# A change to a kernel

A Trainium2 kernel in raw Bass. Each change is traced through the code before it is run; then its result is given, and at the end why.

## The inputs

From the reference program:

~~~python
kernel_name = 'mk_recurrent_d2_jaxref_r4_1934f0'
~~~

The reference program's inputs, by name, type and shape:

~~~text
L0_attn_x: float32 [8, 512, 256]
L0_attn_w_qkv: float32 [768, 256]
L0_attn_w_out: float32 [256, 256]
L0_ffn_w_gate: int32 [768, 256]
L0_ffn_w_up: int32 [768, 256]
L0_ffn_w_down: int32 [256, 768]
L1_attn_in_proj_w: float32 [256, 768]
L1_attn_in_proj_b: float32 [768]
L1_attn_short_w: float32 [256, 1, 3]
L1_attn_short_b: float32 [256]
L1_attn_fw1: float32 [1, 64]
L1_attn_fb1: float32 [64]
L1_attn_fw2: float32 [64, 128]
L1_attn_fb2: float32 [128]
L1_attn_fw3: float32 [128, 512]
L1_attn_fb3: float32 [512]
L1_attn_out_w: float32 [256, 256]
L1_attn_out_b: float32 [256]
L1_ffn_wg1: float32 [256, 64]
L1_ffn_bg1: float32 [64]
L1_ffn_wg2: float32 [64, 40]
L1_ffn_bg2: float32 [40]
L1_ffn_We: float32 [20, 256, 256]
L1_ffn_be: float32 [20, 256]
~~~

## The kernel

This version passes the check below. Parts that the changes do not touch are left out, as marked.

~~~python
import math
import numpy as np
import concourse.bass as bass
from concourse import mybir
from contextlib import ExitStack
F32 = mybir.dt.float32
F32R = mybir.dt.float32r
F16 = mybir.dt.float16
I32 = mybir.dt.int32
U32 = mybir.dt.uint32
ALU = mybir.AluOpType
ACT = mybir.ActivationFunctionType
AX = mybir.AxisListType
P = 128
B, T, C = 8, 512, 256
NT = T // P
CC = C // P
NH, HD = 16, 16
NG, GH = 4, 4
SCALE = 1.0 / math.sqrt(HD)
FF = 768
NF = FF // P
# ... lines 23 to 29 stand in the diff
CAP = B * T
# ... lines 31 to 33 left out
HI, LO = 0, 1
# ... lines 35 to 41 stand in the diff
    if isinstance(value, int) and value <= 0:
        return
    eng.wait_ge(sem, value)
def program(nc, x, wqkvT, woutT, wguT, wdT, wg1, bg1, wg2, bg2, winT, bin_, short, wo2, bo2, fw1, fb1, fw2, fb2,
            fw3, fb3, We, be, ident_c, ramp_c, pos_c, dft_c, idft_c, out):
    x1_rows = nc.dram_tensor("x1_rows", (B, T, C), F32, kind="Internal").ap()
    xn2T_parts = nc.dram_tensor("xn2T_parts", (B, P, 2, CC, T), F32, kind="Internal").ap()
    qk_parts = nc.dram_tensor("qk_parts", (2, 2, P, 2, T), F32, kind="Internal").ap()
# ... lines 50 to 52 left out
    with ctx:
        sem = lambda name: ctx.enter_context(nc.semaphore(name))
        cursor = [-(-nc.sbuf_base // 32) * 32]
        def size(shape, dt):
            n = 2 if dt == F16 else 4
            for s in shape[1:]:
                n *= s
            return -(-n // 32) * 32
        def keep(name, shape, dt=F32):
            off = cursor[0]
            cursor[0] += size(shape, dt)
            return nc.alloc_sbuf_tensor_at(name, shape, dt, offset=off)
# ... lines 65 to 70 left out
        def at(name, shape, offset, dt=F32):
            return nc.alloc_sbuf_tensor_at(name, shape, dt, offset=offset)
        ident = keep("ident", [P, P])
# ... lines 74 to 76 left out
        nothing = keep("nothing", [P, C])
# ... lines 78 to 88 left out
        cnt = keep("cnt", [P, NT, NE], F16)
        xn2 = keep("xn2", [P, NT, C])
# ... lines 91 to 98 stand in the diff
        xin = keep("xin", [P, NT, C])
# ... lines 100 to 104 left out
        Wd = keep("Wd", [P, NF, C], F32R)
# ... lines 106 to 113 stand in the diff
        xres = keep("xres", [P, NT, C])
        (qhl, khl), e1 = share(("qhl", [P, 2, 2, T], F32R), ("khl", [P, 2, 2, T], F32R))
        (OT, On), e2 = share(("OT", [P, NG, T], F32), ("On", [P, NT, C], F32))
        cursor[0] = max(e1, e2)
        xn2T_at = cursor[0]
        (xn2T,), _ = share(("xn2T", [P, 2, CC, T], F32R))
        (OnT,), _ = share(("OnT", [P, CC, T], F32))
# ... lines 121 to 137 left out
        rinv = keep("rinv", [P, NT, NH])
        idle_p = keep("idle_p", [P, NH])
        idle_v = keep("idle_v", [P, 2])
# ... lines 141 to 147 stand in the diff
        early_at = cursor[0]
        mrow = keep("mrow", [2 * GH * NT, P])
        stats = keep("stats", [P, NT, 6])
        wes_at = cursor[0]
        (PT,), e1 = share(("PT", [P, 2, GH, 1280], F32))
        (sil, h32, h), e2 = share(("sil", [P, 2, T], F32), ("h32", [P, 2, T], F32), ("h", [P, NF, 2, T], F32R))
        assert 4 * T * (4 + 2 * FIRST_HALF) <= 4 * GH * 1280
        (st_qkv, st_gu, st_d, st_g1), e3 = share(
            ("st_qkv", [P, CC, 3 * C], F32), ("st_gu", [P, CC, 2 * FF], I32),
            ("st_d", [P, NF, C], I32), ("st_g1", [P, CC, P], F32))
        cursor[0] = max(e1, e2, e3)
        assert cursor[0] <= nc.sbuf_usable_end
        idle32 = at("idle32", [P, T], e3, F32R)
        idle16 = at("idle16", [P, T], e3 + size([P, T], F32), F16)
        assert e3 + size([P, T], F32) + size([P, T], F16) <= max(e1, e2)
        cursor[0] = Wqkv_at
        fw1s = keep("fw1s", [1, 64]); posr = keep("posr", [1, T]); fb1c = keep("fb1c", [64, 1])
        fw2s = keep("fw2s", [64, P]); fb2c = keep("fb2c", [P, 1]); fw3s = keep("fw3s", [P, C])
        fb3b = keep("fb3b", [P, C]); st_f = keep("st_f", [P, 2, FQ]); h1s = keep("h1s", [64, T])
        assert cursor[0] <= xin_at
        HN = at("HN", [P, 2, 2, C], Wqkv_at)
        tmp = at("tmp", [P, 4, 2 * C], Wqkv_at + size([P, 2, 2, C], F32))
        h2s = at("h2s", [P, T], xin_at)
        cursor[0] = xin_at + size([P, T], F32)
# ... lines 172 to 176 left out
        cursor[0] = xn_at
        spread = keep("spread", [P, 2, NBLK])
        col = keep("col", [P, 4])
# ... lines 180 to 185 left out
        cursor[0] = xnT_at
# ... lines 187 to 190 left out
        cursor[0] = qs_at
# ... lines 192 to 215 left out
        cursor[0] = early_at
# ... lines 217 to 219 left out
        cursor[0] = early_at + size(mrow.shape, F32)
# ... lines 221 to 224 left out
        cursor[0] = onehot_at
# ... lines 226 to 237 left out
        PS = ctx.enter_context(nc.psum_tensor("PS", [P, 8, T], F32))
        def f(ap):
            return ap.bitcast(F32)
# ... lines 241 to 250 left out
        m_in = sem("m_in"); r_pool = sem("r_pool"); r_dve = sem("r_dve"); r_ps = sem("r_ps"); r_tab = sem("r_tab")
# ... lines 252 to 466 left out
        def pe_turn(pe, b):
# ... lines 468 to 475 left out
            else:
# ... lines 477 to 484 stand in the diff
        names = """x_in ln_var ln_std ln_done tx xnT_hi xnT_lo qk_ps qk_hi qk_lo v_ps v_sb
            gu_ps silu_sb h32_sb h_hi h_lo h_lo_last down_ps g_sb ln2_var ln2_std ln2_done cnt counted counts_in ranked sent t2 xn2T_hi xn2T_lo hg_ps hg_sb
# ... lines 487 to 516 stand in the diff
        def route_step(dve, b, n, ins, wait=True):
# ... lines 518 to 520 left out
        def ranks(dve, b, bank, part):
            if part == 0:
# ... lines 523 to 529 left out
                dve.tensor_tensor(next_row[:, :], next_row[:, :], PS[:, bank, NE * NT:NE * NT + NE], ALU.add
                                  ).then_inc(S["counts_in"], 1)
            if part == 1:
                for k in range(TOPK):
                    route_step(dve, b, 15 + k, dve.tensor_reduce(
                        out=posf[:, :, k], in_=onehot[:, k, :, :], op=ALU.add, axis=AX.X), wait=k > 0)
# ... lines 536 to 540 left out
        COUNT_BANK = (1, 3)
# ... lines 542 to 545 left out
        def attention_sync(sp):
# ... lines 547 to 549 left out
            def spill(b, pieces=range(4)):
# ... lines 551 to 553 left out
                for m, (src, n) in [(m, ((qhl, 0), (khl, 1))[m % 2]) for m in pieces]:
                    sp.wait_ge(S["qk_lo"], 4 * b + m + 1)
                    sp.dma_start(qk_parts[n, m // 2], f(src[:, m // 2, :, :])).then_inc(S["spilt"][m // 2], 16)
            def stack(b, g):
                if g == 0:
                    sp.wait_ge(S["spilt"][0], 32 * (b + 1))
# ... lines 560 to 574 stand in the diff
                             ).then_inc(S["x1_out"], 16)
# ... lines 576 to 578 left out
            def load_res(b):
# ... lines 580 to 586 stand in the diff
            def load_filter():
                sp.wait_ge(S["qk_ps"], 4 * B)
                sp.wait_ge(S["v_ps"], 2 * B)
                for dst, src in ((fw1s[:, :], fw1), (posr[:, :], pos_c), (fb1c[:, :], fb1), (fw2s[:, :], fw2),
# ... lines 591 to 593 left out
                    sp.dma_start(dst, src).then_inc(m_in, 16)
            def load_convolution():
                sp.wait_ge(S["st_ps"], 48 * B)
# ... lines 597 to 627 left out
                    clear_spare()
            def load_weights():
                sp.dma_start(st_qkv[:, :, :], wqkvT.rearrange("(c p) n -> p c n", p=P)).then_inc(qkv_in, 16)
                sp.dma_start(ident[:, :], ident_c).then_inc(ident_in, 16)
                sp.dma_start(st_gu[:, :, :], wguT.rearrange("(c p) n -> p c n", p=P)).then_inc(gu_in, 16)
                sp.dma_start(st_d[:, :, :], wdT.rearrange("(c p) n -> p c n", p=P)).then_inc(d_in, 16)
                sp.dma_start(st_g1[:, :, :], wg1.rearrange("(c p) n -> p c n", p=P)).then_inc(g1_in, 16)
                sp.dma_start(Wout[:, :, :], woutT.rearrange("(c p) n -> p c n", p=P)).then_inc(rest_in, 16)
                sp.dma_start(Wg2[:, :], wg2).then_inc(rest_in, 16)
                sp.dma_start(bg1c[:, :], bg1).then_inc(rest_in, 16)
                sp.dma_start(bg2b[:, :], bg2.partition_broadcast(P)).then_inc(rest_in, 16)
                sp.dma_start(ramp[:, :], ramp_c.partition_broadcast(P)).then_inc(rest_in, 16)
                sp.dma_start(tile_col[:, :], ramp_c.rearrange("o p -> p o")).then_inc(rest_in, 16)
            load_x(0)
            load_weights()
            load_x(1)
# ... lines 644 to 654 stand in the diff
            sequence(B - 2, ahead=False)
# ... lines 656 to 679 left out
        def attention_tensor(pe):
# ... lines 681 to 725 left out
            def project_v(b, tiles):
                for t in tiles:
                    if t == 0:
                        at_least(pe, S["exped"], 48 * b)
                    if t == 2:
                        at_least(pe, S["ot_sb"], NG * b)
                    last = split_products(PS[:, 6 + t // 2, C * (t % 2):C * (t % 2) + C],
                                          lambda i, c: xnT[:, i, c, P * t:P * t + P],
                                          lambda j, c: Wqkv[:, j, c, 2 * C:3 * C])
                    if t % 2:
                        last.then_inc(S["v_ps"], 1)
            def gate_up(b, tiles, halves=range(2)):
                for i in tiles:
                    bank = BANK[i]
                    gate_first = halves[0] == 0
                    if not gate_first:
                        assert i < 2
                    elif i == 0:
                        at_least(pe, S["maxed"], NU * NG * b)
                        pe.wait_ge(S["xnT_hi"], b + 1)
                        pe.wait_ge(S["xnT_lo"], b + 1)
                    elif i == 1:
                        at_least(pe, S["mrow_sb"], NG * b)
                        if isinstance(b, int) and b == 0:
                            pe.wait_ge(S["qk_lo"], 4)
                    elif i == 2:
                        at_least(pe, S["exped"], 48 * b)
                    elif i == 3:
                        pe.wait_ge(S["v_sb"], 2 * (b + 1))
                    elif i >= 4:
                        pe.wait_ge(S["h32_sb"], NF * b + i - 1)
                    for half in halves:
                        o = FF * half + P * i
                        last = split_products(PS[:, bank + half, :],
                                              lambda i_, c: Wgu[:, c, o:o + P],
                                              lambda j, c: xnT[:, j, c, :], pairs=((HI, HI), (HI, LO)))
                        last.then_inc(S["gu_ps"], 1)
            def down(b, first):
# ... lines 764 to 767 left out
                for n in range(2):
                    if n == 1 and not first:
                        route_transposes(b - 1)
                    for i in range(NF):
# ... lines 772 to 777 left out
                        for t in (2 * n, 2 * n + 1):
                            for part in (HI, LO):
                                ins = pe.matmul(PS[:, n, C * (t % 2):C * (t % 2) + C],
# ... lines 781 to 783 left out
                                                skip_group_check=True)
# ... lines 785 to 808 left out
            def counts(b, bank):
                pe.wait_ge(S["cnt"], b + 1)
                of = lambda t, n: cnt[:, t:t + n, :].rearrange("p t e -> p (t e)")
                pe.matmul(PS[:, bank, 0:NE * NT], before[:, :], of(0, NT), start=True, stop=False, skip_group_check=True)
                for t in range(1, NT + 1):
                    last = pe.matmul(PS[:, bank, NE * t:NE * NT + NE], ones16[:, :], of(0, NT + 1 - t),
                                     start=False, stop=t == NT, skip_group_check=True)
                last.then_inc(S["counted"], 1)
# ... lines 817 to 830 left out
            def filter_spectrum(half, part):
                if half == 0 and part == 0:
                    pe.wait_ge(S["mrow_sb"], NG * B)
                    pe.wait_ge(f_lo, 1)
                    pe.wait_ge(t_lo, 1)
                transform_part(pe, v2, SPECTRUM_BANK[half, part], half, part, f_ps)
            def unit(b, g, u):
                slot = slot_of(g, u)
                if u == 0:
                    pe.wait_ge(S["stack_in"][g], STACKED * (b + 1))
                if g == 0 and u == 0:
                    at_least(pe, S["xn2T_lo"], b)
                elif g == 0 and u == 1:
                    pe.wait_ge(S["xnT_lo"], up_to(b + 2))
                    pe.wait_ge(S["h32_sb"], NF * (b + 1))
                elif g == 1 and u == 0:
                    pe.wait_ge(S["qk_lo"], 4 * up_to(b + 2))
                    pe.wait_ge(S["g_sb"], 2 * (b + 1))
                    if isinstance(b, int) and b == B - 1:
                        pe.wait_ge(f_cf, 1)
                elif u == 0:
                    pe.wait_ge(S["maxed"], NU * (NG * b + g))
                elif u == 1:
# ... lines 854 to 891 stand in the diff
                    if g == 0:
                        at_least(pe, S["lg_in"], b)
                    pe.wait_ge(S["exped"], 48 * b + 12 * (g + 1))
                    pe.wait_ge(S["masked"], 16 * b + 4 * (g + 1))
                for kt in tiles:
                    for j in range(GH):
                        last = pe.matmul(PS[32 * j:32 * j + 32, 7, P * kt:T], V[:, kt, GH * g + j, :],
                                         PT[:, g % 2, j, COL[kt]:COL[kt] + T - P * kt],
# ... lines 900 to 940 stand in the diff
# ... lines 941 to 965 left out
            def sequence(b, first=False, last=False):
                gate_up(b, range(EARLY, NF))
                if not last:
                    transposed_x(b + 1)
                if first:
# ... lines 971 to 978 stand in the diff
                unit(b, 0, 1)
                for u in range(2, NU):
                    if not last and u < NU - 1:
# ... lines 982 to 1056 left out
        def attention_scalar(act):
# ... lines 1058 to 1061 left out
            def split_qk(b):
                for m in range(4):
# ... lines 1064 to 1067 left out
                    dst = khl if m % 2 else qhl
# ... lines 1069 to 1077 left out
            def silu_of_gate(b, i):
                act.wait_ge(S["gu_ps"], 2 * NF * b + 2 * i + 1)
                if i == 0:
                    at_least(act, S["pv"], NG * b - 1)
                if i == FIRST_HALF:
                    at_least(act, S["pv"], NG * b)
                if i >= 2:
                    act.wait_ge(S["h32_sb"], NF * b + i - 1)
                act.activation(sil[:, i % 2, :], PS[:, BANK[i], :], ACT.Silu, scale=QSCALE
                               ).then_inc(S["silu_sb"], 1)
            def hidden(b, i):
# ... lines 1089 to 1091 left out
                act.activation(h[:, i, HI, :], h32[:, i % 2, :], ACT.Copy).then_inc(S["h_hi"], 1)
            def gate_of_output(b, first, last):
                if not last:
                    split_x(b + 1)
                for n in range(2):
# ... lines 1097 to 1101 left out
                    act.activation(G[:, 2 * n:2 * n + 2, :].rearrange("p t e -> p (t e)"), PS[:, n, :],
                                   ACT.Silu, scale=QSCALE).then_inc(S["g_sb"], 1)
            def split_x1(b):
                act.wait_ge(S["t2"], b + 1)
                act.wait_ge(S["op"], 2 * (b + 1))
                act.activation(xn2T[:, HI, :, :], PS[:, 2:4, :], ACT.Copy).then_inc(S["xn2T_hi"], 1)
            def route_hidden(b):
                act.wait_ge(S["hg_ps"], b + 1)
                act.activation(hgT[:, :], PS[:, 7, :], ACT.Gelu, bias=bg1c[:, 0:1]).then_inc(S["hg_sb"], 1)
# ... lines 1111 to 1127 stand in the diff
                    for half in S["spilt"]:
# ... lines 1129 to 1147 stand in the diff
                act.wait_ge(f_ps, 2)
                act.activation(h2s[:, :], PS[:, 1, :], ACT.Gelu, bias=fb2c[:, 0:1]).then_inc(f_sb, 1)
            def filter_high():
                act.wait_ge(f_cf, 1)
                act.activation(v2[:, HI, :, :], Zf[:, :, :], ACT.Copy).then_inc(f_hi, 1)
            def spectrum_imaginary(half):
                act.wait_ge(f_ps, 5 + 2 * half)
                act.activation(HB[:, half, :, :].rearrange("p a c -> p (a c)"), PS[:, SPECTRUM_BANK[half, 1], :],
                               ACT.Copy).then_inc(h_sb, 1)
            def spectrum_real(half):
                act.wait_ge(f_ps, 4 + 2 * half)
                for dst in (HA, HN):
                    act.activation(dst[:, half, :, :].rearrange("p a c -> p (a c)"),
                                   PS[:, SPECTRUM_BANK[half, 0], :], ACT.Copy).then_inc(h_sb, 1)
# ... lines 1162 to 1166 left out
            def sequence(b, first=False, last=False):
# ... lines 1168 to 1187 left out
                if last:
                    act.wait_ge(U["win_in"], 16 * 3)
                    act.activation(Win[:, HI, :, :], st_win[:, :, :], ACT.Copy).then_inc(t_hi, 1)
                    spectrum_imaginary(0)
                split_output(b)
# ... lines 1193 to 1206 stand in the diff
                    act.wait_ge(qkv_lo, 1)
                if i == 2:
                    act.wait_ge(v_ones, 1)
                    keep_v(0)
                    act.wait_ge(d_in, 16)
                    act.activation(Wd[:, :, :], st_d[:, :, :], ACT.Copy).then_inc(d_sb, 1)
                    act.wait_ge(d_sb, 1)
                silu_of_gate(0, i)
# ... lines 1215 to 1222 stand in the diff
            with act.Fori(1, B - 1) as b:
# ... lines 1224 to 1237 left out
        def attention_vector(dve):
            NORM_X = (xin, stats, mv, veps, rstd, xn, "ln_var", "ln_std", "ln_done")
            NORM_X1 = (xres, stats2, mv2, veps2, rstd2, xn2, "ln2_var", "ln2_std", "ln2_done")
            def norm_stats(b, norm):
                src, st, _, _, _, _, var_sem, _, _ = norm
# ... lines 1243 to 1249 left out
            def norm_variance(b, norm):
                _, st, m_, ve, _, _, var_sem, _, _ = norm
# ... lines 1252 to 1258 left out
            def norm_rows(b, norm):
                src, _, m_, _, rs, dst, _, std_sem, done_sem = norm
# ... lines 1261 to 1274 left out
            def split_qk(b, tiles):
                for m in tiles:
                    dve.wait_ge(S["qk_hi"], 4 * b + m + 1)
                    dst = khl if m % 2 else qhl
# ... lines 1279 to 1302 left out
            def route_choice(b, part):
# ... lines 1304 to 1322 left out
                if part == 3:
                    for k in range(TOPK):
                        route_step(dve, b, 10 + k, dve.tensor_tensor(
                            onehot[:, k, :, :], ramp[:, 0:NE].unsqueeze(1).to_broadcast([P, NT, NE]),
                            chf[:, :, k].unsqueeze(2).to_broadcast([P, NT, NE]), ALU.is_equal), wait=k > 0)
                    dve.tensor_tensor(cnt[:, :, :], onehot[:, 0, :, :], onehot[:, 1, :, :], ALU.add
# ... lines 1329 to 1354 stand in the diff
                for n in range(2):
                    made_ = dve.tensor_tensor(Zf[:, 2 * n:2 * n + 2, :],
                                              PS[:, n, :].rearrange("p (t c) -> p t c", t=2),
                                              fb3b[:, :].unsqueeze(1).to_broadcast([P, 2, C]), ALU.add)
# ... lines 1359 to 1399 left out
            def normed_heads(b):
                for qt in range(NT):
# ... lines 1402 to 1405 left out
                    heads = PS[:, qt, :].rearrange("p (h x) -> p h x", x=2 * HD)
# ... lines 1407 to 1485 left out
            def block_tables():
# ... lines 1487 to 1525 left out
                dve.scalar_tensor_tensor(out=more[:, :], in0=per[:, 0, :], scalar=float(P), in1=per[:, 7, :],
                                         op0=ALU.mult, op1=ALU.subtract)
                assert tables + 2 == made[0]
                assert tables == PLAN_STEPS
                dve.wait_ge(r_ps, 1)
# ... lines 1531 to 1543 stand in the diff
                              ).then_inc(qkv_lo, 1)
            split_x(0)
            dve.wait_ge(gu_in, 16)
# ... lines 1547 to 1554 left out
            dve.wait_ge(rest_in, REST)
# ... lines 1556 to 1573 left out
        def attention_gpsimd(pool):
# ... lines 1575 to 1577 left out
            def hidden_low(b, i):
                pool.wait_ge(S["h_hi"], NF * b + i + 1)
                pool.tensor_tensor(h[:, i, LO, :], h32[:, i % 2, :], f(h[:, i, HI, :]), ALU.subtract
                                   ).then_inc(S["h_lo"], 1)
            def masks(b, ahead):
# ... lines 1583 to 1590 stand in the diff
                        first = p[:, 0:1024].rearrange("p (a k) -> p a k", a=2)[:, :, 0:P]
                        second = p[:, 896:896 + 2 * P].rearrange("p (a k) -> p a k", a=2)
                        for blocks in (first, second):
                            last = pool.affine_select(out=blocks, in_=blocks, compare_op=ALU.is_ge, fill=0.0,
                                                      base=0, pattern=[[0, 2], [1, P]], channel_multiplier=-1)
                        last.then_inc(S["masked"], 1)
            def sequence(b, first=False, last=False, ahead=True):
# ... lines 1598 to 1624 left out
                            send(pool, t, k)
# ... lines 1626 to 1632 stand in the diff
            pool.wait_ge(k_ones, 2)
            power(0, veps, rstd, "ln_var", "ln_std")
            pool.wait_ge(S["ln_done"], NT)
# ... lines 1636 to 1647 stand in the diff
            power(1, veps, rstd, "ln_var", "ln_std")
            sequence(0, first=True)
# ... lines 1650 to 1663 left out
        xb_in = [sem(f"xb_in{h_}") for h_ in range(AHEAD // HALF)]
        yb_out = [sem(f"yb_out{h_}") for h_ in range(2)]
        transposed = sem("e_tr_of")
        NI = NBLK // RING
        POS_PARTS = 8
        def pos_in_blocks(dve, part):
# ... lines 1670 to 1679 left out
            elif part < 7:
# ... lines 1681 to 1684 left out
                else:
                    step(part + 1, dve.tensor_reduce(out=flat(of_row[:, :, :, :]), in_=look2[:, :, :], op=ALU.add,
                                                     axis=AX.X))
# ... lines 1688 to 1699 left out
        def load_block(sp, block, row, after=0):
# ... lines 1701 to 1708 left out
        def experts_sync(sp):
# ... lines 1710 to 1713 left out
            for n in range(NBLK):
                if n == 1:
                    continue
                row = first_rows[n] if n in first_rows else row_of_block(sp, n)
# ... lines 1718 to 1818 left out
        cursor[0] = wes_at
# ... lines 1820 to 1824 left out
        X = {n: sem("x_" + n) for n in "idle prem acc_sb sg_sb prod out_sb".split()}
# ... lines 1826 to 1981 left out
    half = T // 2
# ... lines 1983 to 2027 left out
~~~

## The check

Each version is built for the chip and then run in the instruction-level simulator with its race detector on. The run must end, and the outputs must be finite and agree with the reference within bounds. A version can fail by a data race, a semaphore race, a deadlock, NaN or inf, wrong values, a read of memory that it has not written, or a refusal by the build. The simulator fills memory that was never written with NaN and refuses most reads of bytes that still belong to an earlier tile.

## Change 1, to the kernel above

~~~diff
--- before.py
+++ after.py
@@ -23,7 +23,9 @@
 QSCALE = 1.0 / 127.0
 EPS = 1e-5
 MASK = -10000.0 / SCALE
-KS = 96
+HALF_ROWS = 64
+PARTS = 48
+KS = 50
 HG = 64
 NE, TOPK = 20, 2
 NBLK = B * T * TOPK // P + NE
@@ -35,7 +37,6 @@
 EARLY = 3
 FIRST_HALF = 3
 ZW = 448
-M0 = 64
 PAIRS = ((HI, HI), (HI, LO), (LO, HI))
 Q_PARTS, K_PARTS = zip(*PAIRS)
 def at_least(eng, sem, value):
@@ -91,8 +92,7 @@
         masks_at = cursor[0]
         before = keep("before", [P, P], F16)
         ones16 = keep("ones16", [P, P], F16)
-        ident16 = keep("ident16", [P, P], F16)
-        mask16 = keep("mask16", [P, P], F16)
+        ident16 = keep("ident16", [P, 2, P], F16)
         Wqkv_at = cursor[0]
         Wqkv = keep("Wqkv", [P, 2, CC, 3 * C], F32R)
         xin_at = cursor[0]
@@ -106,8 +106,10 @@
         xnT_at = cursor[0]
         xnT = keep("xnT", [P, 2, CC, T], F32R)
         qs_at = cursor[0]
-        qs = keep("qs", [KS, NH, T], F32R)
-        ks = keep("ks", [KS, NH, T], F32R)
+        qs = keep("qs", [P, NH // 2, T], F32R)
+        ks = keep("ks", [P, NH // 2, T], F32R)
+        mask16 = at("mask16", [P, 2, P], cursor[0], F16)
+        cursor[0] += 2 * size([P, NH // 2, T], F32R)
         V_at = cursor[0]
         V = keep("V", [P, NT, NH, 2 * HD])
         G = keep("G", [P, NT, C])
@@ -141,7 +143,7 @@
         idle_a = keep("idle_a", [P, 1])
         Mneg = keep("Mneg", [P, 1, NT, GH])
         Mhi = keep("Mhi", [P, NT, GH], F32R)
-        Mparts = keep("Mparts", [P, 2, GH, NT])
+        Mparts = keep("Mparts", [P, 2, 2, GH // 2, NT])
         mv = keep("mv", [P, NT, 2])
         veps = keep("veps", [P, NT])
         rstd = keep("rstd", [P, NT])
@@ -477,8 +479,8 @@
                 back_second(pe, b)
                 forward(pe, b + 1)
             project_out(pe, b, last)
-        qkv_in = sem("qkv_in"); ident_in = sem("ident_in"); gu_in = sem("gu_in"); d_in = sem("d_in"); g1_in = sem("g1_in")
-        rest_in = sem("rest_in"); w_ms = sem("w_ms"); k_ones = sem("k_ones"); i_zero = sem("i_zero"); q_zero = sem("q_zero"); q_cleared = sem("q_cleared")
+        qkv_in = sem("qkv_in"); ident_in = sem("ident_in"); halves_in = sem("halves_in"); gu_in = sem("gu_in"); d_in = sem("d_in"); g1_in = sem("g1_in")
+        rest_in = sem("rest_in"); w_ms = sem("w_ms"); k_ones = sem("k_ones"); i_zero = sem("i_zero"); q_zero = sem("q_zero")
         v_ones = sem("v_ones"); qkv_hi = sem("qkv_hi"); qkv_lo = sem("qkv_lo"); g1_hi = sem("g1_hi"); g1_lo = sem("g1_lo")
         gu_sb = sem("gu_sb"); d_sb = sem("d_sb"); id16 = sem("id16")
         REST = 16 * 6
@@ -487,30 +489,37 @@
             lg_ps lg_in lge_sb x1_out xn2T_out xres_in unit maxed m_parts mt mrow_sb m_in st_ps
             exped masked pv ot_sb otr rinv_sb on_sb ont ont_0 ont_1 op y_sb x1_sb step spare_clear x1_half"""
         S = {n: sem("s_" + n) for n in names.split()}
-        UNITS = ((3, (0, 1), 512), (3, (2, 3), 512), (2, (0, 1), 384), (2, (2, 3), 384),
-                 (1, (0, 1, 2, 3), 256), (0, (0, 1, 2, 3), 128))
+        UNITS = ((3, (0,), 512), (3, (1,), 512), (2, (0,), 384), (2, (1,), 384), (1, (0, 1), 256), (0, (0, 1), 128))
         NU = len(UNITS)
         BANK = (2, 0, 4, 6, 4, 6)
-        PIECES = (((0, 0, 0),), ((1, 0, 512), (3, 384, 896)), ((2, 0, 1024),))
+        PIECES = (((0, 0),), ((1, 0), (3, 384)), ((2, 0),))
         WIDTH = (512, 512, 256)
+        WINDOWS = 6
         COL = {0: 0, 1: 512, 2: 1024, 3: 896}
         def slot_of(g, u):
             if g == 0:
                 return 2 if u % 2 == 0 else 4
             return 2 * (((NU + 1) * g + u + 1) % 2)
         def scores_of_unit(slot, u):
-            qt, heads, keys = UNITS[u]
+            _, pairs, keys = UNITS[u]
+            n = len(pairs)
+            begin = (256, 0) if keys == 128 else (0, 0)
+            places = [[PS[:, slot + e, begin[e] + keys * x:begin[e] + keys * x + keys] for e in range(2)]
+                      for x in range(n)]
+            of_bank = [PS[:, slot + e, begin[e]:begin[e] + keys * n].rearrange("p (x k) -> p x k", x=n)
+                       for e in range(2)]
             if keys > 256:
-                return [PS[:, slot + n, 0:keys] for n in range(2)], PS[:, slot:slot + 2, 0:keys]
-            if keys == 256:
-                both = PS[:, slot:slot + 2, :].rearrange("p a (b k) -> p (a b) k", b=2)
-                return [PS[:, slot + n // 2, 256 * (n % 2):256 * (n % 2) + 256] for n in range(4)], both
-            return ([PS[:, slot, 128 * n:128 * n + 128] for n in range(4)],
-                    PS[:, slot, :].rearrange("p (a k) -> p a k", a=4))
+                return places, of_bank, PS[:, slot:slot + 2, 0:keys]
+            every = PS[:, slot:slot + 2, :].rearrange("p e k -> p (e k)")[:, begin[0]:begin[0] + keys * 2 * n]
+            return places, of_bank, every.rearrange("p (j k) -> p j k", j=2 * n)
+        def rows_of(e):
+            return slice(HALF_ROWS * e, HALF_ROWS * e + KS)
+        def piece_of(g, w, e):
+            return 12 * g + 2 * w + e
         S["mhi"] = sem("s_mhi")
         S["stack_in"] = [sem(f"s_stack_in{g}") for g in range(NG)]
         S["spilt"] = [sem(f"s_spilt{m}") for m in range(2)]
-        STACKED = 16 * 7
+        STACKED = 16 * 14
         def up_to(b):
             return min(b, B) if isinstance(b, int) else b
         ROUTE_STEPS = 16
@@ -560,15 +569,19 @@
                 at_least(sp, S["st_ps"], 48 * (b - 1) + 12 * (g + 1))
                 if g == 2:
                     sp.wait_ge(S["spilt"][1], 32 * (b + 1))
-                sp.dma_start(f(qs[M0:M0 + 2, GH * g:GH * g + GH, :]),
-                             nothing[0:2, :].unsqueeze(1).to_broadcast([2, GH * T // C, C])
-                             ).then_inc(S["stack_in"][g], 16)
+                for e in range(2):
+                    row = HALF_ROWS * e + PARTS
+                    sp.dma_start(f(qs[row:row + 2, 2 * g:2 * g + 2, :]),
+                                 nothing[0:2, :].unsqueeze(1).to_broadcast([2, 2 * T // C, C])
+                                 ).then_inc(S["stack_in"][g], 16)
                 for n, (dst, parts) in enumerate(((qs, Q_PARTS), (ks, K_PARTS))):
                     for blk, part in enumerate(parts):
-                        sp.dma_start(
-                            f(dst[HD * blk:HD * blk + HD, GH * g:GH * g + GH, :]),
-                            qk_parts[n, g // 2, 64 * (g % 2):64 * (g % 2) + 64, part, :].rearrange(
-                                "(h d) t -> d h t", d=HD)).then_inc(S["stack_in"][g], 16)
+                        for e in range(2):
+                            row, src = HALF_ROWS * e + HD * blk, 64 * (g % 2) + 32 * e
+                            sp.dma_start(
+                                f(dst[row:row + HD, 2 * g:2 * g + 2, :]),
+                                qk_parts[n, g // 2, src:src + 32, part, :].rearrange("(x d) t -> d x t", d=HD)
+                                ).then_inc(S["stack_in"][g], 16)
             def store(b):
                 sp.wait_ge(S["x1_sb"], b + 1)
                 sp.dma_start(x1_rows[b].rearrange("(t p) d -> p t d", p=P), xres[:, :, :]
@@ -580,7 +593,10 @@
                 sp.dma_start(xres[:, :, :], x[b].rearrange("(t p) d -> p t d", p=P)).then_inc(S["xres_in"], 16)
             def rows_of_maxima(b, g):
                 sp.wait_ge(S["mrow_sb"], NG * b + g + 1)
-                sp.dma_start(f(qs[M0:M0 + 2, GH * g:GH * g + GH, :]), mrow[:, :]).then_inc(S["m_in"], 16)
+                for e in range(2):
+                    row = HALF_ROWS * e + PARTS
+                    sp.dma_start(f(qs[row:row + 2, 2 * g:2 * g + 2, :]), mrow[GH * NT * e:GH * NT * e + GH * NT, :]
+                                 ).then_inc(S["m_in"], 16)
             def clear_spare():
                 sp.dma_start(slots_in.rearrange("(e r) d -> r e d", r=CAP)[0:P, :, :],
                              nothing[:, :].unsqueeze(1).to_broadcast([P, NE, C])).then_inc(S["spare_clear"], 16)
@@ -644,11 +660,15 @@
             spill(0)
             for g in range(NG):
                 sp.wait_ge(k_ones, g + 1)
-                if g < 2:
-                    sp.wait_ge(q_zero, g + 2)
-                else:
-                    sp.wait_ge(q_cleared, g - 1)
+                if g == 0:
+                    sp.wait_ge(q_zero, 1)
                 stack(0, g)
+            sp.wait_ge(w_ms, 3)
+            sp.wait_ge(id16, 1)
+            for tile in (ident16, mask16):
+                for e in range(2):
+                    sp.dma_start(tile[HALF_ROWS * e:HALF_ROWS * e + HALF_ROWS, 1, :],
+                                 tile[HALF_ROWS * (1 - e):HALF_ROWS * (1 - e) + HALF_ROWS, 0, :]).then_inc(halves_in, 16)
             sequence(0, first=True)
             with sp.Fori(1, B - 2) as b:
                 sequence(b)
@@ -854,38 +874,41 @@
                     pe.wait_ge(S["mrow_sb"], NG * b + g)
                 else:
                     pe.wait_ge(S["maxed"], NU * (NG * b + g) + u - 1)
-                qt, heads, keys = UNITS[u]
-                places, _ = scores_of_unit(slot, u)
-                a_bank = 1 if keys > 256 else T // keys
-                for n, (j, out) in enumerate(zip(heads, places)):
-                    hd = GH * g + j
-                    pe.matmul(out, qs[:, hd, P * qt:P * qt + P], ks[:, hd, 0:keys], start=n % a_bank == 0,
-                              stop=False, skip_group_check=True)
-                for n in range(len(heads) // a_bank):
-                    diagonal = PS[:, slot + n, 0:keys * a_bank].rearrange("p (a k) -> p a k", a=a_bank)
-                    last = pe.matmul(diagonal[:, :, keys - P:keys], ident16[:, :],
-                                     mask16[:, :].unsqueeze(1).to_broadcast([P, a_bank, P]),
-                                     start=False, stop=True, skip_group_check=True)
+                qt, pairs, keys = UNITS[u]
+                places, of_bank, _ = scores_of_unit(slot, u)
+                for x, pair in zip(pairs, places):
+                    for e, out in enumerate(pair):
+                        pe.matmul(out, qs[rows_of(e), 2 * g + x, P * qt:P * qt + P], ks[rows_of(e), 2 * g + x, 0:keys],
+                                  start=x == pairs[0], stop=False, skip_group_check=True)
+                for n in range(2):
+                    for e in range(2):
+                        half = slice(HALF_ROWS * e, HALF_ROWS * e + HALF_ROWS)
+                        last = pe.matmul(of_bank[e][:, :, keys - P:keys], ident16[half, n, :],
+                                         mask16[half, n, :].unsqueeze(1).to_broadcast([HALF_ROWS, len(pairs), P]),
+                                         start=False, stop=n == 1, skip_group_check=True)
                 last.then_inc(S["unit"], 1)
             def maxima_as_rows(b, g):
                 slot = slot_of(g, NU)
                 pe.wait_ge(S["m_parts"], NG * b + g + 1)
-                pe.matmul(PS[0:2 * GH * NT, slot, 0:P], Mparts[:, :, :, :].rearrange("p r j t -> p (r j t)"),
+                pe.matmul(PS[0:2 * GH * NT, slot, 0:P], Mparts[:, :, :, :, :].rearrange("p e r x t -> p (e r x t)"),
                           ident[:, :], start=True, stop=True).then_inc(S["mt"], 1)
-            def transposed_scores(b, g, j):
-                hd = GH * g + j
-                if hd == 0:
+            def transposed_scores(b, g, w):
+                x, n = w // 3, w % 3
+                c = piece_of(g, w, 0)
+                if c == 0:
                     pe.wait_ge(S["xnT_lo"], up_to(b + 2))
                     pe.wait_ge(S["h32_sb"], NF * (b + 1))
-                if j == 0:
-                    pe.wait_ge(S["m_in"], 16 * (NG * b + g + 1))
-                for n, piece in enumerate(PIECES):
-                    if hd > 0:
-                        pe.wait_ge(S["exped"], 48 * b + 3 * (hd - 1) + n + 1)
-                    for kt, col, _ in piece:
-                        last = pe.matmul(PS[:, 4 + n, col:col + T - P * kt], ks[:, hd, P * kt:P * kt + P],
-                                         qs[:, hd, P * kt:T], start=True, stop=True)
-                    last.then_inc(S["st_ps"], 1)
+                else:
+                    pe.wait_ge(S["exped"], 48 * b + c - 1)
+                if w == 0:
+                    pe.wait_ge(S["m_in"], 32 * (NG * b + g + 1))
+                for kt, col in PIECES[n]:
+                    for e in range(2):
+                        last = pe.matmul(PS[:, 4 + (c + e) % 3, col:col + T - P * kt],
+                                         ks[rows_of(e), 2 * g + x, P * kt:P * kt + P],
+                                         qs[rows_of(e), 2 * g + x, P * kt:T], start=True, stop=True)
+                        if (kt, col) == PIECES[n][-1]:
+                            last.then_inc(S["st_ps"], 1)
             def values(b, g, tiles):
                 if 0 in tiles:
                     at_least(pe, S["ot_sb"], NG * b + g)
@@ -900,41 +923,47 @@
                                          start=kt == 0, stop=kt == NT - 1, skip_group_check=True)
                 if NT - 1 in tiles:
                     last.then_inc(S["pv"], 1)
-            SPECTRUM = {(NG, 1): (0, 0)}
-            GATES = {(NG - 1, NU): ((0,), (0,)), (NG, 1): ((0,), (1,)), (NG, 2): ((1,), (0,)),
-                     (NG, NU): ((1,), (1,))}
-            COUNT_AT = (4, 5)
-            TURNED_AT = (1, 3, 4, 5)
-            VALUES_AT = {1: (0, 1), 5: (2,)}
+            LATE = 2
             def attention(b, first, last):
-                for s in range(1, NG + 2):
-                    for u in range(NU + 1):
-                        if s < NG and u < NU:
-                            unit(b, s, u)
-                        if s == NG + 1 and u == 0 and not last:
-                            project_v(b + 1, (0,))
-                        if s == NG + 1 and u == 1:
-                            values(b, s - 2, range(NT))
-                        elif 2 <= s <= NG and u in VALUES_AT:
-                            values(b, s - 2, VALUES_AT[u])
-                        if s == NG + 1 and u == 2 and not last:
-                            project_v(b + 1, (1,))
-                        if s == 1 and u == 1 and not first:
+                for g in range(1, NG):
+                    for u in range(NU):
+                        unit(b, g, u)
+                        if u >= LATE:
+                            transposed_scores(b, g - 1, u - LATE)
+                        elif g > 1:
+                            transposed_scores(b, g - 2, WINDOWS - LATE + u)
+                        if g == 1 and u == 1 and not first:
                             route_logits(b - 1)
-                        if s == NG and u == COUNT_AT[last] and not first:
-                            counts(b - 1, COUNT_BANK[last])
-                        if s == NG and u == NU and not first:
-                            pe.wait_ge(S["counts_in"], b)
-                        if (s, u) in GATES and not last:
-                            gate_up(b + 1, *GATES[s, u])
-                        if last and (s, u) in SPECTRUM:
-                            filter_spectrum(*SPECTRUM[s, u])
-                        if s <= NG and u in TURNED_AT:
-                            transposed_scores(b, s - 1, TURNED_AT.index(u))
-                        if 2 <= s <= NG and u == NU - 1:
-                            values(b, s - 2, (3,))
-                    if s < NG:
-                        maxima_as_rows(b, s)
+                    if g > 1:
+                        values(b, g - 2, range(NT))
+                    maxima_as_rows(b, g)
+                for w in range(WINDOWS - LATE, WINDOWS):
+                    transposed_scores(b, NG - 2, w)
+                if not last:
+                    gate_up(b + 1, (0,), (0,))
+                else:
+                    filter_spectrum(0, 0)
+                transposed_scores(b, NG - 1, 0)
+                if not last:
+                    gate_up(b + 1, (0,), (1,))
+                transposed_scores(b, NG - 1, 1)
+                transposed_scores(b, NG - 1, 2)
+                if not first:
+                    counts(b - 1, COUNT_BANK[last])
+                transposed_scores(b, NG - 1, 3)
+                values(b, NG - 2, range(NT))
+                transposed_scores(b, NG - 1, 4)
+                if not last:
+                    gate_up(b + 1, (1,), (0,))
+                transposed_scores(b, NG - 1, 5)
+                if not first:
+                    pe.wait_ge(S["counts_in"], b)
+                if not last:
+                    gate_up(b + 1, (1,), (1,))
+                    project_v(b + 1, (0,))
+                values(b, NG - 1, range(NT))
+                if not last:
+                    project_v(b + 1, (1,))
             def heads_as_rows(b, last):
                 for qt in range(NT):
                     if qt == 0:
@@ -971,8 +1000,7 @@
                     pe.wait_ge(d_sb, 1)
                 down(b, first)
                 if first:
-                    pe.wait_ge(w_ms, 3)
-                    pe.wait_ge(id16, 1)
+                    pe.wait_ge(halves_in, 64)
                 unit(b, 0, 0)
                 if last:
                     filter_step(0)
@@ -1111,17 +1139,18 @@
             def route_exps(b):
                 act.wait_ge(S["lg_in"], b + 1)
                 act.activation(lge[:, :, :], lg[:, :, :], ACT.Exp).then_inc(S["lge_sb"], 1)
-            def exps(b, g, j):
-                if j == 0 and g >= 2:
+            def exps(b, g, w):
+                if w == 0 and g >= 2:
                     act.wait_ge(S["pv"], NG * b + g - 1)
-                if g == 0 and j == 0:
+                if g == 0 and w == 0:
                     at_least(act, S["pv"], NG * b)
                     act.wait_ge(S["down_ps"], 2 * (b + 1))
-                hd = GH * g + j
-                for n, width in enumerate(WIDTH):
-                    act.wait_ge(S["st_ps"], 48 * b + 3 * hd + n + 1)
-                    act.activation(PT[:, g % 2, j, 512 * n:512 * n + width], PS[:, 4 + n, 0:width], ACT.Exp,
-                                   scale=SCALE).then_inc(S["exped"], 1)
+                x, n = w // 3, w % 3
+                for e in range(2):
+                    c = piece_of(g, w, e)
+                    act.wait_ge(S["st_ps"], 48 * b + c + 1)
+                    act.activation(PT[:, g % 2, 2 * e + x, 512 * n:512 * n + WIDTH[n]], PS[:, 4 + c % 3, 0:WIDTH[n]],
+                                   ACT.Exp, scale=SCALE).then_inc(S["exped"], 1)
             def keep_heads(b, g):
                 act.wait_ge(S["pv"], NG * b + g + 1)
                 if g == 0:
@@ -1129,19 +1158,17 @@
                         act.wait_ge(half, 32 * up_to(b + 2))
                 act.activation(OT[:, g, :], PS[:, 7, :], ACT.Copy).then_inc(S["ot_sb"], 1)
             def attention(b, first, last):
-                for s in range(1, NG + 2):
-                    if s >= 3:
-                        keep_heads(b, s - 3)
-                    if s == 3 and not first:
-                        route_exps(b - 1)
-                    if s == NG + 1 and not last:
-                        silu_of_gate(b + 1, 0)
-                        silu_of_gate(b + 1, 1)
-                    if s <= NG:
-                        for j in range(GH):
-                            exps(b, s - 1, j)
-                    if s == NG + 1:
-                        keep_heads(b, NG - 1)
+                for g in range(NG):
+                    for w in range(WINDOWS):
+                        exps(b, g, w)
+                        if g > 0 and w == WINDOWS - 3:
+                            keep_heads(b, g - 1)
+                            if g == 1 and not first:
+                                route_exps(b - 1)
+                if not last:
+                    silu_of_gate(b + 1, 0)
+                    silu_of_gate(b + 1, 1)
+                keep_heads(b, NG - 1)
             def filter_hidden():
                 act.wait_ge(f_ps, 1)
                 act.activation(h1s[:, :], PS[0:64, 0, :], ACT.Gelu, bias=fb1c[:, 0:1]).then_inc(f_sb, 1)
@@ -1193,14 +1220,12 @@
                 if not last:
                     silu_of_gate(b + 1, 2)
                     hidden(b + 1, 2)
-            act.wait_ge(q_zero, 1)
-            for g in (2, 3):
-                act.activation(qs[:, GH * g:GH * g + GH, :].rearrange("p h t -> p (h t)"),
-                               nothing[0:KS, 0:1].to_broadcast([KS, GH * T]), ACT.Copy).then_inc(q_cleared, 1)
             act.wait_ge(qkv_in, 16)
             act.activation(Wqkv[:, HI, :, :], st_qkv[:, :, :], ACT.Copy).then_inc(qkv_hi, 1)
             split_x(0)
             split_qk(0)
+            act.wait_ge(ident_in, 16)
+            act.activation(ident16[:, 0, :], ident[:, :], ACT.Copy).then_inc(id16, 1)
             for i in range(EARLY):
                 if i == 0:
                     act.wait_ge(gu_sb, 1)
@@ -1215,8 +1240,6 @@
                 hidden(0, i)
             act.wait_ge(g1_in, 16)
             act.activation(Wg1[:, HI, :, :], st_g1[:, :, :], ACT.Copy).then_inc(g1_hi, 1)
-            act.wait_ge(ident_in, 16)
-            act.activation(ident16[:, :], ident[:, :], ACT.Copy).then_inc(id16, 1)
             act.wait_ge(g1_lo, 1)
             act.wait_ge(rest_in, REST)
             sequence(0, first=True)
@@ -1329,26 +1352,30 @@
                                       ).then_inc(S["cnt"], 1)
             def maxima(b, g, u):
                 slot = slot_of(g, u)
-                qt, heads, keys = UNITS[u]
+                qt, pairs, keys = UNITS[u]
                 dve.wait_ge(S["unit"], NU * (NG * b + g) + u + 1)
                 if u == 0 and not (isinstance(b, int) and b == 0 and g == 0):
                     dve.wait_ge(S["m_parts"], NG * b + g)
-                _, all_of = scores_of_unit(slot, u)
-                dve.tensor_reduce(out=Mneg[:, 0, qt, heads[0]:heads[-1] + 1], in_=all_of, op=ALU.max, axis=AX.X,
-                                  negate=True).then_inc(S["maxed"], 1)
+                _, _, every = scores_of_unit(slot, u)
+                of_tile = Mneg[:, 0, qt, :]
+                if len(pairs) == 1:
+                    of_tile = of_tile.rearrange("p (e x) -> p x e", x=2)[:, pairs[0], :]
+                dve.tensor_reduce(out=of_tile, in_=every, op=ALU.max, axis=AX.X, negate=True
+                                  ).then_inc(S["maxed"], 1)
             def parts_of_maxima(b, g):
                 dve.wait_ge(S["maxed"], NU * (NG * b + g + 1))
                 at_least(dve, S["mt"], NG * b + g)
                 dve.tensor_copy(Mhi[:, :, :], Mneg[:, 0, :, :]).then_inc(S["mhi"], 1)
                 dve.wait_ge(S["mhi"], NG * b + g + 1)
-                by_tile = lambda r: Mparts[:, r, :, :].rearrange("p j t -> p t j")
-                dve.tensor_copy(by_tile(HI), f(Mhi[:, :, :]))
-                dve.tensor_tensor(by_tile(LO), Mneg[:, 0, :, :], f(Mhi[:, :, :]), ALU.subtract
+                by_tile = lambda r: Mparts[:, :, r, :, :].rearrange("p e x t -> p t e x")
+                by_half = lambda ap: ap.rearrange("p t (e x) -> p t e x", e=2)
+                dve.tensor_copy(by_tile(HI), by_half(f(Mhi[:, :, :])))
+                dve.tensor_tensor(by_tile(LO), by_half(Mneg[:, 0, :, :]), by_half(f(Mhi[:, :, :])), ALU.subtract
                                   ).then_inc(S["m_parts"], 1)
             def rows_of_maxima(b, g):
                 slot = slot_of(g, NU)
                 dve.wait_ge(S["mt"], NG * b + g + 1)
-                at_least(dve, S["m_in"], 16 * (NG * b + g))
+                at_least(dve, S["m_in"], 32 * (NG * b + g))
                 dve.tensor_copy(mrow[:, :], PS[0:2 * GH * NT, slot, 0:P]).then_inc(S["mrow_sb"], 1)
             def filter_rows():
                 dve.wait_ge(f_ps, 3)
@@ -1531,13 +1558,9 @@
                 dve.tensor_scalar(block_expert[:, :], PS[:, 4, 0:NBLK], float(NE - 1), None, ALU.min
                                   ).then_inc(r_tab, 1)
                 dve.tensor_copy(block_row[:, :], PS[:, 4, 128:128 + NBLK]).then_inc(r_tab, 1)
-            def clear_queries(g):
-                dve.memset(f(qs[:, GH * g:GH * g + GH, :]), 0.0).then_inc(q_zero, 1)
             dve.memset(f(idle32[:, :]), 0.0).then_inc(i_zero, 1)
             dve.memset(idle16[:, :], 0.0).then_inc(i_zero, 1)
             dve.memset(nothing[:, :], 0.0).then_inc(q_zero, 1)
-            clear_queries(0)
-            clear_queries(1)
             norm(0, NORM_X)
             dve.wait_ge(qkv_hi, 1)
             dve.tensor_tensor(Wqkv[:, LO, :, :], st_qkv[:, :, :], f(Wqkv[:, HI, :, :]), ALU.subtract
@@ -1583,8 +1606,9 @@
                 for g in range(NG):
                     if g == NG - 1 and ahead:
                         power(b + 2, veps, rstd, "ln_var", "ln_std")
-                    for j in range(GH):
-                        pool.wait_ge(S["exped"], 48 * b + 3 * (GH * g + j + 1))
+                    for x, e in ((0, 0), (0, 1), (1, 0), (1, 1)):
+                        j = 2 * e + x
+                        pool.wait_ge(S["exped"], 48 * b + piece_of(g, 3 * x + 2, e) + 1)
                         pool.tensor_tensor(idle_p[:, GH * g + j:GH * g + j + 1], neghalf[:, 0:1],
                                            neghalf[:, 0:1], ALU.mult)
                         p = PT[:, g % 2, j, :]
@@ -1626,7 +1650,7 @@
                 if not last:
                     hidden_low(b + 1, 2)
             def keys_of_ones(g):
-                pool.memset(f(ks[:, GH * g:GH * g + GH, :]), 1.0).then_inc(k_ones, 1)
+                pool.memset(f(ks[:, 2 * g:2 * g + 2, :]), 1.0).then_inc(k_ones, 1)
             pool.memset(neghalf[:, :], -0.5)
             keys_of_ones(0)
             keys_of_ones(1)
@@ -1636,12 +1660,12 @@
             keys_of_ones(2)
             keys_of_ones(3)
             pool.memset(V[:, :, :, :], 1.0).then_inc(v_ones, 1)
-            pool.memset(mask16[:, :], 0.0).then_inc(w_ms, 1)
+            pool.memset(mask16[:, 0, :], 0.0).then_inc(w_ms, 1)
             pool.memset(ones16[:, :], 1.0).then_inc(w_ms, 1)
             pool.wait_ge(w_ms, 2)
             pool.affine_select(out=before[:, :], in_=ones16[:, :], compare_op=ALU.is_gt, fill=0.0, base=0,
                                pattern=[[1, P]], channel_multiplier=-1)
-            pool.affine_select(out=mask16[:, :], in_=mask16[:, :], compare_op=ALU.is_ge, fill=MASK, base=0,
+            pool.affine_select(out=mask16[:, 0, :], in_=mask16[:, 0, :], compare_op=ALU.is_ge, fill=MASK, base=0,
                                pattern=[[-1, P]], channel_multiplier=1).then_inc(w_ms, 1)
             for i in range(EARLY):
                 hidden_low(0, i)
~~~

### Trace

1. Hunks in order.
 - Constants: `KS` 96→50, new `HALF_ROWS` 64 and `PARTS` 48, `M0` dropped.
 - SBUF: `ident16` becomes [P,2,P]; `mask16` moves behind `ks`; `qs`, `ks` become [P,8,T]; `Mparts` becomes [P,2,2,2,4].
 - Semaphores: `q_cleared` out, `halves_in` in.
 - `UNITS`, `PIECES`, `scores_of_unit`, `rows_of`, `piece_of`; `STACKED` 16*14.
 - SP: `stack`, `rows_of_maxima`, start waits, four copies of halves.
 - PE: `unit`, `maxima_as_rows`, `transposed_scores`, `attention`, first wait on `halves_in`.
 - ACT: `exps`, `attention`; clearing removed, `id16` earlier.
 - DVE: `maxima`, `parts_of_maxima`, `m_in` count, clearing removed.
 - Pool: `masks` order, `keys_of_ones`, `mask16[:, 0, :]`.

2. Space. `ident16` takes 512 bytes where two 256-byte tiles stood. Old `qs`+`ks` were 2×32768 bytes; now 2×16384, then `cursor[0] += 2 * size(...)` adds 32768. `V_at` does not move. `mask16` occupies the first 512 bytes of that added room, so it overlaps neither `ks` nor `V`. Does a later overlay from `qs_at` overwrite it? `load_convolution` waits `st_ps` at `48 * B`. That increment follows every unit on PE, whose matmuls complete in program order, so mask reads are finished. The overlays themselves are left out.

3. Who writes `qs` and `ks`? `stack` writes rows 64e+0..47 in three 16-row blocks and zeros in 64e+48..49. `ks` rows 48,49,112,113 hold 1.0 from `keys_of_ones`, and later stacks write only 48 rows per half. Matmuls read `rows_of(e)`, that is 0..49 and 64..113. Rows 50..63 of `qs` are never written; does anything read them? K=50 stops before them. DMA count: 2 zeros + 2×3×2 = 14, matching `STACKED = 16 * 14`. The zero source is 4×256 = 1024 elements per row, the destination 2×512. The dropped clears are therefore not needed; `q_zero` 1 still guards `nothing`, and `k_ones` g+1 guards the ones.

4. Head order. Source `64*(g%2)+32e`, then `(x d)`: head j=2e+x. `exps` writes `PT[..., 2 * e + x, ...]`, and `values` uses `GH*g+j`. In `maxima`, keys 512 gives [P,2] over e, written to Mneg columns x and x+2 through `"p (e x) -> p x e"`. Keys 256 flatten to (e,x,256). Keys 128 start at 256: e0 occupies 256..511 of the first bank and e1 0..255 of the second, contiguous and in order e,x. All agree.

5. Row tiles. The Trainium skill (PSUM) says TensorE writes from different row tiles of one tiling mode into one bank × quadrant collide. Does any bank get both halves unsynchronised? In `unit`, scores and masks of e write only `slot + e`. The first score there has start true (`x == pairs[0]`); the second x finds clear bits and overwrites. Masks follow with K=64 in the same half. n=0 adds mask rows of half e; n=1 uses swapped copies and adds the other half. Both halves of the mask reach both heads.

6. `transposed_scores`: piece c goes to bank 4+c%3. For g=0,w=0: c=0 bank 4, c=1 bank 5. For w=1: c=2 bank 6, c=3 bank 4, after `exped` ≥ 1, which is piece 0 read. For g=1,w=2: c=16,17, wait ≥ 15; the earlier users are 13 and 14, and 15 exps cover 0..14. For the last, c=46,47 wait 45 covers 44. Pieces c and c+3 have opposite halves, but the ACT read separates them. 48 is a multiple of 3, so the rotation is intact across batches. Each window increments `st_ps` twice: 24×2 = 48. In piece 1 columns 0..383 and 384..511 are filled; the second start clears bits, not data. First-use banks: `m_in` follows all group-0 maxima on 4,5; `h32_sb` covers the gate banks.

7. Slots: units with g≥1 alternate banks 0,1 and 2,3. The 128-key unit now also uses the second bank of its slot, which the slot's `maxed` wait already releases. `counts` into bank 1 follows `gate_up(b+1,(0,),(0,))` with its wait for all `maxed`; on the last batch bank 3 follows `filter_spectrum`, which waits `mrow_sb`. `gate_up` on bank 1 follows `counts_in`. These close.

8. Does the new PE/ACT interleaving lock? PE g=2: ts(0,4), ts(0,5), ts(1,0..3), values(0). ACT: exps(0,*), exps(1,0..3), then `keep_heads(0)`. ts(1,3) waits `exped` 17, available before `keep_heads`; values(0) needs 12 and `masked` 4. Then `pv` releases ACT. Next, ts(1,4) needs 19 of 20. values(1) needs `ot_sb` 1, given. exps(2,0) needs `pv` 1. Last group: ts(3,3) needs 41, exps(3,0..2) give 42; values(2) comes before ts(3,4), which needs 43, and `keep_heads(2)` after exps(3,3) gets its `pv`. After ts(3,5) all 48 exps run, so `project_v` passes.

9. SP cycle? ts(0,5) now falls after `maxima_as_rows(1)`. Suppose SP issues stack(b+1,0) before rows(1): it waits `st_ps` 12. PE reaches ts(0,5) at g=2,u=1 needing only `mrow_sb` of g=1, and DVE needs `m_in` of g=0. `m_in` of g=1 is first needed at u=2. No cycle. `keep_heads(0)` also waits both `spilt`, now before exps(1,4). If SP stacked group 1 before spilling the second half, ACT would block. The SP sequence is left out, so this stays unproven; `stack` itself waits `spilt[0]` at g=0, which puts at least the first half ahead.

10. Maxima rows: `(e r x t)` gives 16 rows per half, and `mrow[16e:16e+16]` maps to [r, x, (t p)], 2048 elements each side. Two DMAs make 32 per group; the PE and DVE waits use 32. The `by_tile` output and both `by_half` inputs have three free dimensions as written; the Trainium skill (DVE operands) gives `s3s3d3_tt` three 3-D patterns, so it fits provided the partition is not counted; SBUF's page carries partitions separately as `num_active_channels`.

11. Halves copies: SP waits `w_ms` 3 and `id16` 1, so copy 0 of both tiles is complete. Four DMAs give 64, matching `pe.wait_ge(halves_in, 64)`, which also carries the old waits. `id16` follows `split_qk(0)` and `ident_in`, both independent of SP's later work; Pool's `w_ms` needs only `ln_done`. No cycle.

12. Pool waits 12g+5, 6, 11, 12: each is the last piece of its head. `sil` overlays PT half 0; `silu_of_gate(b+1,0)` waits `pv` 4(b+1)-1, values(2). Closed.

13. No fault is found in the printed lines. The riskiest new access is two row halves sharing banks 4..6, closed by `pe.wait_ge(S["exped"], 48 * b + c - 1)`. The remaining doubt is the unseen SP order around `spill`, which would show as a deadlock. The forecast is a pass.

Verdict before the run: it passes the check (chance of passing: 77 in 100).

### Result

The version passed the check. It also gave the right result on a Trainium2 chip.

## Why change 1 passed

A near version failed with a data race:

~~~text
RaceCondition: Serialization hazard (Pool instruction with Q7 core 4 reading SBUF partitions 64-79 then Pool instruction with Q7 core 0 reading SBUF partitions 64-79): the earlier instruction is Pool instruction #15 and engine Pool is only synchronized with Pool instructions through #14 when the current instruction issues; two Q7 cores both reading, or both writing, the same 16 SBUF partitions at the same time can corrupt data and hang the Pool engine (seen on trn2 hardware). Make the Pool engine wait for the earlier instruction's completion before it issues the current one.
Earlier instruction:
[cut]
~~~

From that version to this one (the hunks that bear on the fault; 4 others are left out):

~~~diff
--- before.py
+++ after.py
@@ -668,4 +664,10 @@
                     sp.wait_ge(q_zero, 1)
                 stack(0, g)
+            sp.wait_ge(w_ms, 3)
+            sp.wait_ge(id16, 1)
+            for tile in (ident16, mask16):
+                for e in range(2):
+                    sp.dma_start(tile[HALF_ROWS * e:HALF_ROWS * e + HALF_ROWS, 1, :],
+                                 tile[HALF_ROWS * (1 - e):HALF_ROWS * (1 - e) + HALF_ROWS, 0, :]).then_inc(halves_in, 16)
             sequence(0, first=True)
             with sp.Fori(1, B - 2) as b:
@@ -999,6 +1001,5 @@
                 down(b, first)
                 if first:
-                    pe.wait_ge(w_ms, 3)
-                    pe.wait_ge(id16, 1)
+                    pe.wait_ge(halves_in, 64)
                 unit(b, 0, 0)
                 if last:
@@ -1660,14 +1661,11 @@
             keys_of_ones(3)
             pool.memset(V[:, :, :, :], 1.0).then_inc(v_ones, 1)
-            pool.memset(mask16[:, :, :], 0.0).then_inc(w_ms, 1)
+            pool.memset(mask16[:, 0, :], 0.0).then_inc(w_ms, 1)
             pool.memset(ones16[:, :], 1.0).then_inc(w_ms, 1)
             pool.wait_ge(w_ms, 2)
             pool.affine_select(out=before[:, :], in_=ones16[:, :], compare_op=ALU.is_gt, fill=0.0, base=0,
                                pattern=[[1, P]], channel_multiplier=-1)
-            for e in range(2):
-                half = mask16[HALF_ROWS * e:HALF_ROWS * e + HALF_ROWS, :, :]
-                last = pool.affine_select(out=half, in_=half, compare_op=ALU.is_ge, fill=MASK, base=0,
-                                          pattern=[[HALF_ROWS, 2], [-1, P]], channel_multiplier=1)
-            last.then_inc(w_ms, 1)
+            pool.affine_select(out=mask16[:, 0, :], in_=mask16[:, 0, :], compare_op=ALU.is_ge, fill=MASK, base=0,
+                               pattern=[[-1, P]], channel_multiplier=1).then_inc(w_ms, 1)
             for i in range(EARLY):
                 hidden_low(0, i)
~~~

The place that could most easily have broken is the building of the half-swapped mask. PE needs `mask16[half, 1, :]`, with the two 64-row halves exchanged. This version keeps Pool at start partition 0: `pool.affine_select(out=mask16[:, 0, :], in_=mask16[:, 0, :], ...)`. SP makes the exchange by DMA after `sp.wait_ge(w_ms, 3)` and `sp.wait_ge(id16, 1)`, and PE waits `pe.wait_ge(halves_in, 64)`, the total of four DMAs.

The near version ran `affine_select` on `mask16[HALF_ROWS * e:HALF_ROWS * e + HALF_ROWS, :, :]`. For e=1 it starts at partition 64, so core 0 reads 64-79. The message's earlier instruction #15 has core 4 reading those partitions, as a start-0 instruction does. By elimination it is the `affine_select` for `before`, which reads `ones16` on 128 partitions; the e=0 half reaches only 0-63. `pool.wait_ge(w_ms, 2)` covers the memsets but nothing waits for that select. The two reads are of different tiles; the partitions alone decide.

The deciding rule, two unordered cores on the same 16 partitions, comes from the message. The Trainium skill (GPSIMD engine) supplies that consecutive Pool instructions are no barrier between cores. Here both selects start at 0, so each core keeps its own partitions. The bank risk, two row halves sharing banks 4 to 6, is held by `pe.wait_ge(S["exped"], 48 * b + c - 1)`.

The trace in hindsight. The forecast was right. Steps 5, 6 and 8 decided it, with the row halves kept apart per bank and the `exped` counts met. Step 11 is false in "Pool's `w_ms` needs only `ln_done`": the printed Pool lines also wait `k_ones` 2 and `w_ms` 2 and call `power` with `"ln_var"`. Step 11 counted `halves_in` to 64 correctly but never compared the start partitions of neighbouring Pool instructions, the risk the near version exposes. Step 9 left the order of `spill` and `stack` open because the SP sequence is left out; the run ended, which settles that doubt for this version. The other recounted numbers hold, among them 48 pieces, 14 DMAs per stack and 32 per `m_in` group.

To carry over. When a change has Pool work on a partition range starting above 0, compare its start partition with every unwaited Pool instruction before it: where the ranges overlap, a different start gives the same 16 partitions to another core, which is a hazard if both instructions read them or both write them, even in different tiles.
